# A change to a kernel

A Trainium2 kernel in raw Bass. Each change is traced through the code before it is run; then its result is given, and at the end why.

## The inputs

The reference program's inputs, by name, type and shape:

~~~text
L0_attn_x: float32 [2, 2048, 256]
L0_attn_Wq: float32 [256, 256]
L0_attn_bq: float32 [256]
L0_attn_Wk: float32 [256, 256]
L0_attn_bk: float32 [256]
L0_attn_Wv: float32 [256, 256]
L0_attn_bv: float32 [256]
L0_attn_Wo: float32 [256, 256]
L0_attn_bo: float32 [256]
L0_ffn_w1: float32 [8, 256, 128]
L0_ffn_b1: float32 [8, 128]
L0_ffn_w2: float32 [8, 128, 256]
L0_ffn_b2: float32 [8, 256]
L0_ffn_centroids: float32 [8, 256]
L0_ffn_w_route: float32 [8, 256]
L0_c: float32 [2, 256]
L0_wmod: float32 [256, 1536]
~~~

## The kernel

This version passes the check below. Parts that the changes do not touch are left out, as marked.

~~~python
import math
import concourse.bass as bass
from concourse import mybir
from contextlib import ExitStack
F32 = mybir.dt.float32
F32R = mybir.dt.float32r
ALU = mybir.AluOpType
ACT = mybir.ActivationFunctionType
AXX = mybir.AxisListType.X
P = 128
LN_EPS = 1e-5
DEN_EPS = 1e-6
NORM_EPS2 = 1e-24
GATE_MIN = 0.25
class Unit:
    def __init__(self, it, h, n_units, per_batch):
        self.it, self.h, self.n_units, self.per_batch = it, h, n_units, per_batch
    def plus(self, d):
        k = self.h + d
        return Unit(self.it + k // 2 if k // 2 else self.it, k % 2, self.n_units, self.per_batch)
    def __bool__(self):
        return not isinstance(self.it, int) or 0 <= 2 * self.it + self.h < self.n_units
    def nth(self, i):
        return isinstance(self.it, int) and 2 * self.it + self.h == i
    def count(self, n=1, c=0):
        return self.it * (2 * n) + (self.h * n + c)
    def tile(self, t):
        return self.it * 4 + (2 * self.h + t)
    def batch(self):
        return self.it // (self.per_batch // 2)
def wait(eng, sem, value):
    if isinstance(value, int) and value <= 0:
# ... lines 33 to 42 stand in the diff
    S, E = x.shape
    B = cT.shape[1]
    NE, _, HID = w1.shape
    NC = E // P
    NT = S // P
    NU = NT // 2
    UPB = NU // B
# ... lines 50 to 54 left out
    with ctx:
        def sb(name, shape, dt=F32):
            return ctx.enter_context(nc.sbuf_tensor(name, shape, dt))
        def skip(name, n_bytes):
            sb(name, [P, n_bytes // 4])
        def sem(name):
            return ctx.enter_context(nc.semaphore(name))
        def unit(u):
            return Unit(u // 2, u % 2, NU, UPB)
# ... lines 64 to 71 left out
        x_sb = sb("x_sb", [P, NT, E])
        q_sb = sb("q_sb", [P, NT, E])
        ident = sb("ident", [P, P])
        ones_r = sb("ones_r", [P, P], F32R)
        ones_f = ones_r[:, :].bitcast(F32)
# ... lines 77 to 86 left out
        early = sb("early", [P, NC * 6 * E])
        wmod_sb = early[:, :].rearrange("p (c n) -> p c n", c=NC)
        qz = early[:, 0:2 * E].rearrange("p (t e) -> p t e", t=2)
        wv_sb = early[:, 2 * E:4 * E].rearrange("p (c n) -> p c n", c=NC)
        kv_b = early[:, 4 * E:5 * E].rearrange("p (c n) -> p c n", c=NC)
# ... lines 92 to 99 stand in the diff
        mod_row = sb("mod_row", [P, B, 5, E])
        hid_pair = sb("hid_pair", [P, 2, NP * 4 * P], F32R)
# ... lines 102 to 130 stand in the diff
        w2_raw = w_raw[:, NE:2 * NE, :]
# ... lines 132 to 136 left out
        b2_r = sb("b2_r", [P, E], F32R)
# ... lines 138 to 142 left out
        SLOTS = 4
# ... lines 144 to 149 left out
        nat = sb("nat", [P, SLOTS, 2, E])
        nat_e = sb("nat_e", [P, 2, E])
        tr_f = sb("tr_f", [P, 2, NC, 2 * P])
        skip("ahead_of_tr", 192)
        tr_hi = sb("tr_hi", [P, 3, NC, 2 * P], F32R)
        tr_lo = sb("tr_lo", [P, 3, NC, 2 * P], F32R)
# ... lines 156 to 162 stand in the diff
        z = sb("z", [P, 2, NH])
# ... lines 164 to 173 left out
        gT_f = sb("gT_f", [4 * NE, 2, 2 * P])
        gT_r = sb("gT_r", [P, 2, 2 * P], F32R)
        bank = [ctx.enter_context(nc.psum_tensor(f"bank{i}", [P, 512], F32)) for i in range(8)]
# ... lines 177 to 182 stand in the diff
        scratch = bank[1][:, 2 * P + 8 * NE:]
        logit, second_of, g_sel = (
            scratch[:, 2 * i * NE:2 * (i + 1) * NE].rearrange("p (t e) -> p t e", t=2) for i in range(3))
        d_c = sem("d_c"); d_wmod = [sem(f"d_wmod{k}") for k in range(3)]; d_qk = [sem(f"d_qk{c}") for c in range(NC)]
# ... lines 187 to 199 left out
        w_hi_done = sem("w_hi_done"); w_hi_end = sem("w_hi_end"); w_ready = sem("w_ready")
# ... lines 201 to 211 stand in the diff
        e_st = sem("e_st"); e_stats = sem("e_stats"); e_eps = sem("e_eps"); e_pow = sem("e_pow")
# ... lines 213 to 223 left out
        def wait_alone(eng, met, on, value):
            wait(eng, on, value)
            if not isinstance(value, int):
                eng.sem_inc(met, 1)
# ... lines 228 to 233 left out
        def gated(p):
# ... lines 235 to 242 stand in the diff
            return any(u.nth(j) for j in range(2, 5))
        def weight_rows(i, part):
            if isinstance(i, int) and i >= NE:
                return w2_parts[part][:, i - NE:i - NE + 1, :]
            return w1_parts[part][:, bass.ds(i, 1), :]
        def slot_of(u):
            return u.count() % SLOTS
        def rstd_call(u):
# ... lines 251 to 261 stand in the diff
            return bank[1] if u.nth(0) else bank[0]
# ... lines 263 to 269 left out
        def _(sp):
# ... lines 271 to 276 left out
            def load_wmod(k):
                cols_k = slice(k * 2 * E, (k + 1) * 2 * E)
                sp.dma_start(wmod_sb[:, :, cols_k], wmod_chunks[:, :, cols_k]).then_inc(d_wmod[k], 16)
            load_x(0, 0)
            load_wmod(0)
            for c in range(NC):
# ... lines 283 to 288 stand in the diff
            load_x(1, 1)
            sp.dma_start(w1_raw[:, 0, :, :], w1[:, 0:P, :].rearrange("e p j -> p e j")).then_inc(d_w, 16)
# ... lines 291 to 299 stand in the diff
            sp.dma_start(mod_row[:, :, 4, :], mod_dram[:, 4, :].partition_broadcast(P)).then_inc(bo_got, 16)
            sp.wait_ge(modrow_step, 5)
            for g, k in enumerate(MOD_ROWS):
                sp.dma_start(mod_dram[:, k, :], mod_of[32 * g:32 * g + B, :]).then_inc(mod_put, 16)
# ... lines 304 to 309 stand in the diff
                             x_sb[:, bass.ds(u.tile(0), 2), :]).then_inc(y_out[u.h], 16)
            def put_gates(u):
                wait(sp, e_gT, u.count(1, 1))
                sp.dma_start(g_dram[u.h, :, :], gT_f[0:NE, u.h, :]).then_inc(g_put, 16)
# ... lines 314 to 336 left out
        def _(pool):
            gp = nc.gpsimd
# ... lines 339 to 348 left out
            pool.wait_ge(const_step, 4)
# ... lines 350 to 356 stand in the diff
                if not eps_made:
                    gp.tensor_scalar(neg_mean[:, of, :], mv[:, of, :, 0], -1.0, None, ALU.mult)
                    gp.tensor_scalar(var_eps[:, of, :], mv[:, of, :, 1], LN_EPS, None, ALU.add).then_inc(eps, 1)
                wait(pool, eps, made)
                gp.tensor_tensor(rstd[:, of, :], var_eps[:, of, :], halves, ALU.pow).then_inc(power, 1)
                wait(pool, power, made)
                gp.tensor_tensor(neg_mr[:, of, :], neg_mean[:, of, :], rstd[:, of, :], ALU.mult).then_inc(done, 1)
            def rstd_a(u, n=1):
                wait(pool, a_stats, u.count(1, n))
                wait(pool, a_xn, u.count(1, n - SLOTS))
# ... lines 367 to 390 stand in the diff
                gp.tensor_tensor(xt, xt, of_batch(mod_row[:, :, 4, :], u.batch()).to_broadcast([P, 2, E]), ALU.add)\
                  .then_inc(a_bo, 1)
            def step_a(u):
                if u.nth(UPB + 6):
# ... lines 395 to 406 stand in the diff
                    make_prod(unit(0))
# ... lines 408 to 513 left out
            for u in range(1, NU):
                step_a(unit(u))
                if u == UPB - 2:
# ... lines 517 to 536 stand in the diff
            ac.activation(bqk_r[0:1, :], bqk_raw[0:1, :], ACT.Copy).then_inc(bqk_ready, 1)
            def normalise(u):
# ... lines 539 to 546 stand in the diff
                wait(act, a_tp, u.count(1, 1))
                if u.plus(-2):
                    wait(act, a_lo, lo_calls(u.plus(-2)))
                tp = bank[5][:, :].rearrange(chunks, c=NC)
                for c in range(NC):
# ... lines 552 to 561 stand in the diff
            def negative_part(u, t):
                wait(act, a_qk, u.count(2, t + 1))
                ac.activation(e_sb[:, t, :], bank[2 + t][:, :], ACT.Relu, scale=-1.0).then_inc(a_neg, 1)
            def exp_qk(u, t):
                wait(act, a_neg, u.count(2, t + 1))
                ac.activation(e_sb[:, t, :], e_sb[:, t, :], ACT.Exp, scale=-1.0).then_inc(a_exp, 1)
            def keep_ksum_kv():
                act.wait_ge(f_ksum, B)
# ... lines 570 to 583 stand in the diff
            def hi_o(u):
# ... lines 585 to 605 left out
            def square(u):
                wait(act, e_h, u.count(1, 1))
                wait(act, e_rn, u.count(1, -1))
                for t in range(2):
                    ac.activation(xn[:, t, :], nat_e[:, t, :], ACT.Square,
                                  accum_out=h_n2[:, u.h, t:t + 1]).then_inc(e_sq, 1)
# ... lines 612 to 624 stand in the diff
                    hi_e(unit(0))
# ... lines 626 to 629 left out
                if u.nth(UPB + 6):
# ... lines 631 to 636 stand in the diff
                    cast_weights(u.count(1, 1))
# ... lines 638 to 647 left out
            for c, (tp_done, hf, hi) in enumerate(((a_tp_first, a_hf_first, a_hi_first), (a_tp, a_hf, a_hi))):
                act.wait_ge(tp_done, 1)
                ac.activation(tr_f[:, 0, c, :], bank[5 + c][:, 0:2 * P], ACT.Identity,
                              bias=mod_col[:, c, 0:1], scale=mod_col[:, 2 + c, 0:1]).then_inc(hf, 1)
# ... lines 652 to 657 stand in the diff
                    ac.activation(b2_t, b2_raw, ACT.Copy).then_inc(b2_split, 1)
                    act.wait_ge(warm_done, 1)
                else:
                    rows = slice(32 * (part - 1), 32 * (part - 1) + NE)
# ... lines 662 to 678 left out
            def step_e(u):
# ... lines 680 to 683 left out
# ... lines 684 to 690 stand in the diff
# ... lines 691 to 726 left out
        def _(pe):
            te = nc.tensor
            def mm3(out_ap, l_hi, l_lo, r_hi, r_lo, start, stop, shared=False):
                te.matmul(out_ap, l_hi, r_hi, start=start, stop=False, skip_group_check=shared)
                te.matmul(out_ap, l_hi, r_lo, start=False, stop=False, skip_group_check=shared)
                return te.matmul(out_ap, l_lo, r_hi, start=False, stop=stop, skip_group_check=shared)
# ... lines 733 to 739 left out
            def tp_first():
                pe.wait_ge(a_xn, 1)
                for c, done in enumerate((a_tp_first, a_tp)):
                    for t in range(2):
                        last = te.transpose(bank[5 + c][:, t * P:(t + 1) * P], nat[:, 0, t, c * P:(c + 1) * P], ident[:, :])
# ... lines 745 to 756 stand in the diff
                    if u.nth(0) and t == 0:
                        pe.wait_ge(a_hi if c else a_hi_first, 1)
                        pe.wait_ge(qk_ready, c + 1)
                        for w in (wqk_hi, wqk_lo):
                            te.matmul(bank[2][:, :], tr_hi[:, 0, c, 0:P], w[:, c, :], start=(c == 0 and w is wqk_hi), stop=False)
# ... lines 762 to 769 stand in the diff
                te.matmul(bank[2 + t][:, :], ones_r[:, :], bqk_r[:, :], start=False, stop=True).then_inc(a_qk, 1)
# ... lines 771 to 776 stand in the diff
                                         k_sb[:, u.h, t, :], start=(first_of_batch and t == 0 and c == 0),
# ... lines 778 to 790 stand in the diff
                    attend(unit(1))
# ... lines 792 to 797 stand in the diff
# ... lines 798 to 808 left out
                if u.plus(-1):
# ... lines 810 to 817 stand in the diff
                for c in range(NC):
                    last = te.matmul(bank[0][:, k * B:(k + 1) * B], wmod_sb[:, c, k * P:(k + 1) * P],
                                     c_silu[:, c, :], start=(c == 0), stop=(c == NC - 1))
# ... lines 821 to 833 stand in the diff
# ... lines 834 to 837 left out
            def sum_centroids():
                pe.wait_ge(cent_sq_ready, 1)
                pe.wait_ge(modcol_ready, 1)
                for c in range(NC):
                    last = te.matmul(bank[0][:, 0:NE], ones_f, cent_sq[:, c, :], start=(c == 0), stop=(c == NC - 1))
# ... lines 843 to 853 stand in the diff
# ... lines 854 to 863 left out
            def attend(u):
# ... lines 865 to 870 left out
                for t in range(2):
                    tok = slice(t * P, (t + 1) * P)
                    to = bank[0][:, t * E:(t + 1) * E]
# ... lines 874 to 882 left out
            def route(u):
# ... lines 884 to 891 left out
            def first(u, p):
# ... lines 893 to 897 left out
                if u.nth(0) and p == 0:
# ... lines 899 to 905 stand in the diff
                    for c in range(NC):
                        last = mm3(to, w1_hi[:, c, e, :], w1_lo[:, c, e, :], tr_hi[:, h, c, :], tr_lo[:, h, c, :],
                                   c == 0, c == NC - 1)
                last.then_inc(e_f1, 1)
            def second(u, p):
# ... lines 911 to 918 left out
                for t in range(2):
                    tok = slice(t * P, (t + 1) * P)
                    to = sums(u, t)
# ... lines 922 to 999 left out
        def _(dve):
# ... lines 1001 to 1029 left out
            def split_a(u):
                h = u.h
# ... lines 1032 to 1037 stand in the diff
            dve.wait_ge(c_exp_ready, 1)
            ve.tensor_scalar(c_den[:, :, :], c_exp[:, :, :], 1.0, None, ALU.add).then_inc(silu_step, 1)
            ve.bn_stats(stats[:, 0, 1, :], x_sb[:, 1, :]).then_inc(a_st, 1)
# ... lines 1041 to 1055 left out
            stats_a(u0.plus(1))
# ... lines 1057 to 1062 stand in the diff
            dve.wait_ge(d_small, 16 * N_SMALL)
            TT(cent_sq[:, :, :], route_raw[:, :, 0:NE], route_raw[:, :, 0:NE], ALU.mult).then_inc(cent_sq_ready, 1)
# ... lines 1065 to 1083 left out
            def mod_rows_read():
                dve.wait_ge(modrow_done, 1)
                ve.tensor_scalar(gate_sign, gates, 0.0, 2.0, ALU.is_ge, ALU.mult).then_inc(modrow_step, 1)
                for g in (2, 3):
                    rows = slice(32 * g, 32 * g + B)
# ... lines 1089 to 1098 left out
            def bias_o():
                dve.wait_ge(modrow_step, 5)
                TT(ga_bo, bo_raw, mod_of[0:B, :], ALU.mult).then_inc(bo_ready, 1)
            def feature_map(u, t):
                h = u.h
# ... lines 1104 to 1150 stand in the diff
                by_chunk = product[:, :].rearrange(chunks, c=NC)
                TT(by_chunk, by_chunk, mod_row[:, b:b + 1, 0, :].to_broadcast([P, NC, E]), ALU.mult).then_inc(f_m_read, 1)
# ... lines 1153 to 1259 left out
            def step_e(u):
# ... lines 1261 to 1303 left out
                if u and not at_end(u):
# ... lines 1305 to 1314 stand in the diff
            def ahead_of_norm(u):
# ... lines 1316 to 1318 left out
            def step_a(u):
# ... lines 1320 to 1323 left out
                if any(u.nth(j) for j in range(UPB + 5, UPB + 8)):
# ... lines 1325 to 1336 stand in the diff
                    add_attention(unit(1))
# ... lines 1338 to 1348 stand in the diff
                if u.nth(UPB + 4):
# ... lines 1350 to 1356 left out
                    modulate_e(unit(0))
# ... lines 1358 to 1365 stand in the diff
                    mod_rows_clip()
# ... lines 1367 to 1381 left out
def kernel(**inputs):
# ... lines 1383 to 1386 left out
    B, S, E = a["attn_x"].shape
    route = np.concatenate([a["ffn_centroids"].T, a["ffn_w_route"].T], axis=1)
# ... lines 1389 to 1396 stand in the diff
        "b2": np.concatenate([a["ffn_b2"], a["ffn_b2"]]),
        "cT": a["c"].T,
# ... lines 1399 to 1410 left out
~~~

## The check

Each version is built for the chip and then run in the instruction-level simulator with its race detector on. The run must end, and the outputs must be finite and agree with the reference within bounds. A version can fail by a data race, a semaphore race, a deadlock, NaN or inf, wrong values, a read of memory that it has not written, or a refusal by the build. The simulator fills memory that was never written with NaN and refuses most reads of bytes that still belong to an earlier tile.

## Change 1, to the kernel above

~~~diff
--- before.py
+++ after.py
@@ -33,10 +33,10 @@
         return
     eng.wait_ge(sem, value)
 HALVES = (0, 64)
-WARM = (24, 6)
+WARM = 24
 N_SMALL = 3
 MOD_ROWS = (0, 3, 1, 2)
-IN_HALVES = 8
+PLAIN = 3
 SINGLE_POWERS = 8
 BO_STEPS = (6, 8, 8, 10, 14, 15)
 def adaln_block(nc, x, wqkvT, rows, cols, woT, w1, w2, b2, cT, wmod, out):
@@ -92,8 +92,9 @@
         kv_m = early[:, 5 * E:6 * E].rearrange("p (c n) -> p c n", c=NC)
         n_prod = 2 * NH * (D + 1)
         prod = early[:, 6 * E:6 * E + n_prod].rearrange("p (k d) -> p k d", d=D + 1)
-        xk_sb = early[:, 6 * E + n_prod:6 * E + n_prod + NC * NC * (P + B)].rearrange(
-            "p (c k n) -> p c k n", c=NC, k=NC)
+        xk_sb = early[:, 6 * E + n_prod:6 * E + n_prod + NC * E].rearrange("p (c n) -> p c n", c=NC)
+        last_scaled_row = early[:, 0:2 * E]
+        wv_first = early[:, 4 * E:6 * E].rearrange("p (c n) -> p c n", c=NC)
         Z_AHEAD = 5
         z_ahead = early[:, 11 * E - Z_AHEAD * 2 * NH:11 * E].rearrange("p (u t h) -> p u t h", u=Z_AHEAD, t=2)
         mod_col = sb("mod_col", [P, 4, B])
@@ -102,29 +103,30 @@
         hid_hi, hid_lo = (hid_pair[:, i, :].rearrange("p (s j n) -> p s j n", s=NP, j=2) for i in range(2))
         setup_r = hid_pair[:, :, :].rearrange("p i n -> p (i n)")
         n_qk = NC * 2 * E
-        wqk_hi, wqk_lo = (setup_r[:, i * n_qk:(i + 1) * n_qk].rearrange("p (c n) -> p c n", c=NC) for i in range(2))
-        wqk_raw = q_sb[:, 0:NC * 2, :].rearrange("p (c k) e -> p c (k e)", c=NC)
+        wqk_parts = [setup_r[:, i * n_qk:(i + 1) * n_qk].rearrange("p (c n) -> p c n", c=NC) for i in range(4)]
+        wqk_hi, wqk_lo = wqk_parts[0:2]
+        fold_parts = [wqk_parts[2:4], wqk_parts[0:2]]
+        wqk_raw = q_sb[:, 12:12 + NC * 2, :].rearrange("p (c k) e -> p c (k e)", c=NC)
         m_hi = sb("m_hi", [P, B, NC, E], F32R)
         m_lo = sb("m_lo", [P, B, NC, E], F32R)
         skip("ahead_of_qz", 64)
         qz_hi = sb("qz_hi", [P, NC, E], F32R)
         qz_lo = sb("qz_lo", [P, NC, E], F32R)
         hid_g = sb("hid_g", [P, 2, 2, 2 * P])
-        k_sum = hid_g
+        last_row = hid_g[:, :, :, :].rearrange("p s j n -> p (s j n)")[:, 0:3 * E]
         g_bc = sb("g_bc", [P, NP, 2, 2 * P])
         setup_f = g_bc[:, :, :, :].rearrange("p s j n -> p (s j n)")
         bqk_raw, bo_raw = setup_f[0:33, 0:2 * E], setup_f[0:B, 2 * E:3 * E]
         b2_raw = setup_f[0:NE, 3 * E:4 * E]
         mod_of = setup_f[:, 4 * E:5 * E]
-        bqk_t = setup_r[0:33, 2 * n_qk:2 * n_qk + 2 * E]
-        b2_t = setup_r[0:NE, 2 * n_qk + 2 * E:2 * n_qk + 3 * E]
+        b2_t = setup_f[0:NE, 5 * E:6 * E].bitcast(F32R)
+        bqk_t = setup_f[0:33, 6 * E:8 * E].bitcast(F32R)
         gate_sign, gate_abs, gate_size = (q_sb[0:64, 8 + k, :] for k in range(3))
         skip("ahead_of_bqk", 128)
         bqk_r = sb("bqk_r", [P, 2 * E], F32R)
         cols_sb = sb("cols_sb", [P, NC * 2 * NE + NC + NE])
         route_raw = cols_sb[:, 0:NC * 2 * NE].rearrange("p (c n) -> p c n", c=NC)
-        bv_sb = cols_sb[:, NC * 2 * NE:NC * 2 * NE + NC]
-        b1_sb = cols_sb[:, NC * 2 * NE + NC:]
+        b1_sb = cols_sb[:, NC * 2 * NE:NC * 2 * NE + NE]
         wo_sb = sb("wo_sb", [P, NC, E])
         w_raw = q_sb[:, NT - 2 * NE:NT, :]
         w1_raw = w_raw[:, 0:NE, :].rearrange("p (c g) (k j) -> p c (g k) j", c=NC, k=E // HID)
@@ -156,7 +158,7 @@
         e_sb = sb("e_sb", [P, 2, 2 * E])
         k_sb = sb("k_sb", [P, 2, 2, E])
         y_g = k_sb[:, 1, :, :]
-        bv_all = sb("bv_all", [P, NC, B])
+        last_scale = sb("last_scale", [P, NC * B])
         ksum_row = sb("ksum_row", [P, B, E])
         ga_bo = ksum_row[0:B, 0, :]
         den = sb("den", [P, 2, NH])
@@ -177,6 +179,9 @@
         chunks = "p (c n) -> p c n"
         mod_dram = nc.dram_tensor("mod_dram", (B, 5, E), F32, kind="Internal").ap()
         g_dram = nc.dram_tensor("g_dram", (2, NE, 2 * P), F32, kind="Internal").ap()
+        folded = [q_sb[:, 4:4 + NC * 2, :].rearrange("p (c k) e -> p c (k e)", c=NC), tr_f.rearrange("p h c n -> p h (c n)")]
+        c_sum = nat_e[0:B, :, :].rearrange("p t e -> p (t e)")
+        cv_sum, bv_raw = gT_f[0:B, 0, :], gT_f[0:B, 1, :]
         xn = bank[7][:, :].rearrange("p (t e) -> p t e", t=2)
         lgT = bank[1][0:4 * NE, 0:2 * P]
         lg = bank[1][:, 2 * P:2 * P + 8 * NE].rearrange("p (t k) -> p t k", t=2)
@@ -201,11 +206,16 @@
         a_bo = sem("a_bo")
         bqk_step = sem("bqk_step"); qk_hi_end = sem("qk_hi_end"); bqk_ready = sem("bqk_ready")
         a_st = sem("a_st"); a_eps = sem("a_eps"); a_stats = sem("a_stats"); a_pow = sem("a_pow"); a_rstd = sem("a_rstd")
+        a_one = sem("a_one"); d_last = sem("d_last"); d_bv = sem("d_bv")
+        c_made = sem("c_made"); c_kept = sem("c_kept"); scale_made = sem("scale_made")
+        scale_kept = sem("scale_kept"); row_scaled = sem("row_scaled"); folded_made = sem("folded_made")
+        fold_hi = sem("fold_hi"); fold_lo = sem("fold_lo"); d_fold = [sem(f"d_fold{b}") for b in range(B)]
+        cv_made = sem("cv_made"); cv_kept = sem("cv_kept"); v_row = sem("v_row"); v_folded = sem("v_folded"); d_vfold = sem("d_vfold")
         a_tp_first = sem("a_tp_first"); a_hf_first = sem("a_hf_first"); a_hi_first = sem("a_hi_first")
-        a_xn = sem("a_xn"); a_tp = sem("a_tp"); a_hf = sem("a_hf"); a_hi = sem("a_hi"); a_hi_end = sem("a_hi_end"); a_lo = sem("a_lo")
+        a_xn = sem("a_xn"); a_tp = sem("a_tp"); a_hf = sem("a_hf"); a_hi = sem("a_hi"); a_lo = sem("a_lo")
         a_qk = sem("a_qk"); a_exp = sem("a_exp"); a_neg = sem("a_neg")
-        a_fm = sem("a_fm"); a_kst = sem("a_kst"); a_kv = sem("a_kv"); f_acc = sem("f_acc"); f_shift = sem("f_shift"); f_kvt = sem("f_kvt"); f_bv = sem("f_bv")
-        f_ksum = sem("f_ksum"); f_ksrow = sem("f_ksrow"); f_step = sem("f_step"); f_kvm = sem("f_kvm")
+        a_fm = sem("a_fm"); a_kv = sem("a_kv"); f_acc = sem("f_acc"); f_kvt = sem("f_kvt")
+        f_ksum = sem("f_ksum"); f_ksrow = sem("f_ksrow"); f_kvm = sem("f_kvm")
         f_m = sem("f_m"); f_m_hi = sem("f_m_hi"); f_m_read = sem("f_m_read"); f_ready = sem("f_ready")
         o_prod = sem("o_prod"); o_den = sem("o_den"); o_z = sem("o_z"); o_qz = sem("o_qz"); o_tp = sem("o_tp")
         o_hi = sem("o_hi"); o_lo = sem("o_lo"); o_y = sem("o_y"); o_x1 = sem("o_x1")
@@ -235,8 +245,10 @@
             return bank[2 + p][:, :] if p == NP - 1 else hid_g[:, p % 2, :, :].rearrange("p j n -> p (j n)")
         def sums(u, t):
             return bank[7 * t][:, 0:E] if u.nth(NU - 1) else bank[6][:, t * E:(t + 1) * E]
-        def cast_late(u):
-            return any(u.nth(j) for j in range(UPB + 1, NU))
+        def plain(u):
+            return any(u.nth(j) for j in range(PLAIN))
+        def weights_of(u):
+            return wqk_parts[0:2] if plain(u) else fold_parts[u.batch()]
         def weights_late(u):
             return any(u.nth(j) for j in range(UPB + 1, UPB + 4))
         def weights_ahead(u):
@@ -251,11 +263,13 @@
             return u if u < SINGLE_POWERS else SINGLE_POWERS + (u - SINGLE_POWERS) // 2
         def lo_calls(u, t=1):
             k = u.count()
-            return 2 * k + t + 1 if k < IN_HALVES else IN_HALVES + k + 1
+            return 2 * k + t + 1 if k < PLAIN else PLAIN + k + 1
         def xk_bank(b):
             return bank[6 if b else 4][:, :]
         def kvt(b, c):
-            return bank[6][:, E + c * P:E + (c + 1) * P] if b else bank[1][:, c * (P + B):(c + 1) * (P + B)]
+            return bank[6][:, E + c * P:E + (c + 1) * P] if b else bank[1][:, c * P:(c + 1) * P]
+        def last_feature(n):
+            return ident[:, P - 1:P].to_broadcast([P, n])
         def z_of(u):
             return next((z_ahead[:, j, :, :] for j in range(Z_AHEAD) if u.nth(j)), z[:, :, :])
         def norm_bank(u):
@@ -283,6 +297,7 @@
                 sp.dma_start(wqk_raw[:, c, :], wqkvT[c * P:(c + 1) * P, 0:2 * E]).then_inc(d_qk[c], 16)
                 if c == 0:
                     load_x(0, 1)
+            sp.dma_start(last_row, wqkvT[E - 1, :].partition_broadcast(P)).then_inc(d_last, 16)
             load_wmod(1)
             load_wmod(2)
             load_x(1, 0)
@@ -291,9 +306,15 @@
             sp.dma_start(w1_raw[:, 1, :, :], w1[:, P:2 * P, :].rearrange("e p j -> p e j")).then_inc(d_w, 16)
             sp.dma_start(w2_raw, w2.rearrange("e p d -> p e d")).then_inc(d_w, 16)
             sp.dma_start(wo_sb[:, :, :], woT.rearrange("(c p) n -> p c n", p=P)).then_inc(d_wo, 16)
+            def put_rows(b):
+                sp.wait_ge(c_kept, 1)
+                sp.wait_ge(folded_made, NC * (b + 1))
+                sp.dma_start(folded[b][P - 1:P, 1, :], c_sum[b:b + 1, :]).then_inc(d_fold[b], 16)
             for it in range(2, NU // 2):
                 load_x(it, 0)
                 load_x(it, 1)
+                if it == 2:
+                    put_rows(0)
             sp.wait_ge(bo_ready, 1)
             sp.dma_start(mod_dram[:, 4, :], ga_bo).then_inc(bo_put, 16)
             sp.wait_ge(bo_put, 16)
@@ -304,6 +325,11 @@
             sp.wait_ge(mod_put, 16 * len(MOD_ROWS))
             sp.dma_start(mod_row[:, :, 0:4, :], mod_dram[:, 0:4, :].partition_broadcast(P)).then_inc(mod_got, 16)
             sp.dma_start(wv_sb, wqkvT[:, 2 * E:3 * E].rearrange("(c p) n -> p c n", p=P)).then_inc(d_wv, 16)
+            put_rows(1)
+            sp.wait_ge(cv_kept, 1)
+            sp.wait_ge(v_folded, B)
+            for b, to in enumerate((wv_first, wv_sb)):
+                sp.dma_start(to[P - 1:P, 1, :], cv_sum[b:b + 1, :]).then_inc(d_vfold, 16)
             def store(u):
                 wait(sp, e_y, u.count(1, 1))
                 sp.dma_start(out_tiles[:, bass.ds(u.tile(0), 2), :],
@@ -350,7 +376,10 @@
             gp.affine_select(out=heads, in_=heads, compare_op=ALU.is_ge, fill=0.0,
                              base=D - 1, pattern=[[D, P // D], [0, D]], channel_multiplier=-1)\
               .then_inc(const_ready, 1)
-            gp.memset(k_sum[:, :, :, :], 0.0).then_inc(a_kst, 1)
+            gp.memset(nat[:, PLAIN, :, E - 1:E], 1.0).then_inc(a_one, 1)
+            def one_for_last(u):
+                wait(pool, a_tp, u.count(1, 1))
+                gp.memset(nat[:, slot_of(u), :, E - 1:E], 1.0).then_inc(a_one, 1)
             def make_rstd(made, i, n, eps, power, done, eps_made=False):
                 of = slice(i, i + n)
                 halves = minus_half[:, 0:2 * n].rearrange("p (i t) -> p i t", t=2)
@@ -367,24 +396,23 @@
                 make_rstd(rstd_call(u.count()) + 1, slot_of(u), n, a_eps, a_pow, a_rstd)
             def split_lo(u):
                 h = u.h
-                if cast_late(u):
-                    wait(pool, a_hi_end, u.count(1, 1) - (UPB + 1))
-                else:
-                    wait(pool, a_hi, u.count(1, 1))
+                wait(pool, a_hi, u.count(1, 1))
                 wait(pool, a_qk, u.count(2, -2))
-                for t in range(2) if u.count() < IN_HALVES else (None,):
-                    tok = slice(None) if t is None else slice(t * P, (t + 1) * P)
+                for t in range(2):
+                    tok = slice(t * P, (t + 1) * P)
                     gp.tensor_tensor(tr_lo[:, h, :, tok], tr_f[:, h, :, tok], tr_hi[:, h, :, tok].bitcast(F32),
                                      ALU.subtract).then_inc(a_lo, 1)
+            def low_folded(b, c):
+                pool.wait_ge(fold_hi, NC * b + c + 1)
+                gp.tensor_tensor(fold_parts[b][1][:, c, :], folded[b][:, c, :], fold_parts[b][0][:, c, :].bitcast(F32),
+                                 ALU.subtract).then_inc(fold_lo, 1)
             def split_weights_lo(i):
-                pool.wait_ge(w_hi_end, i + 1)
+                if i < 3 or UPB + 1 <= i <= UPB + 3:
+                    pool.wait_ge(w_hi_end, i + 1 if i < 3 else 3 + i - UPB)
+                else:
+                    pool.wait_ge(w_hi_done, i + 1 - 3 - 3 * (i > UPB + 3))
                 gp.tensor_tensor(weight_rows(i, 1), w_raw[:, i:i + 1, :], weight_rows(i, 0).bitcast(F32), ALU.subtract)\
                   .then_inc(w_ready, 1)
-            def add_ksum(u):
-                b = u.batch()
-                wait(pool, a_fm, u.count(2, 2))
-                wait_alone(pool, met_g, a_kst, u.count(1, 1))
-                gp.tensor_tensor(k_sum[:, b, :, :], k_sum[:, b, :, :], k_sb[:, u.h, :, :], ALU.add).then_inc(a_kst, 1)
             def add_bo(u):
                 wait_alone(pool, met_g, a_xn, u.count(1, 1))
                 xt = x_sb[:, bass.ds(u.tile(0), 2), :]
@@ -395,12 +423,20 @@
                     rstd_e(unit(0))
                 if any(u.nth(j) for j in range(SINGLE_POWERS - 2)):
                     rstd_a(u.plus(2))
-                if u.plus(1):
+                if plain(u):
+                    one_for_last(u)
+                if plain(u.plus(1)):
                     split_lo(u.plus(1))
-                if u.plus(-1):
-                    add_ksum(u.plus(-1))
+                if u.nth(1):
+                    for c in range(NC):
+                        low_folded(0, c)
+                if u.nth(5):
+                    for c in range(NC):
+                        low_folded(1, c)
                 if weights_ahead(u):
                     split_weights_lo(u.count(1, -2))
+                if u.plus(-3):
+                    split_weights_lo(u.count())
                 if u.nth(UPB + 2):
                     pool.wait_ge(f_ksrow, 1)
                     gp.memset(prod[:, :, D:D + 1], DEN_EPS)
@@ -517,20 +553,20 @@
                     normalise_centroids()
             norm_e(u0)
             make_qz(unit(2))
-            add_ksum(unit(NU - 1))
             pipeline(gp, step_e, -1, 6, NU - 6)
         @block.scalar
         def _(act):
             ac = nc.scalar
             act.dma_start(c_sb[:, :, :], cT.rearrange("(c p) b -> p c b", p=P)).then_inc(d_c, 16)
-            act.dma_start(bqk_raw[0:1, :], rows[:, 0:2 * E]).then_inc(d_bias, 16)
+            act.dma_start(bqk_raw[0:B, :], rows[0, 0:2 * E].partition_broadcast(B)).then_inc(d_bias, 16)
             act.dma_start(bqk_raw[32:33, :], rows[:, 0:2 * E]).then_inc(d_bias, 16)
             act.wait_ge(d_c, 16)
             ac.activation(c_exp[:, :, :], c_sb[:, :, :], ACT.Exp, scale=-1.0).then_inc(c_exp_ready, 1)
-            small = [(bo_raw, rows[0, 2 * E:3 * E].partition_broadcast(B)), (cols_sb[:, :], cols), (b2_raw, b2[0:NE, :])]
+            small = [(bo_raw, rows[0, 2 * E:3 * E].partition_broadcast(B)), (cols_sb[:, 0:NC * 2 * NE + NE], cols), (b2_raw, b2[0:NE, :])]
             assert len(small) == N_SMALL
             for to, of in small:
                 act.dma_start(to, of).then_inc(d_small, 16)
+            act.dma_start(bv_raw, rows[0, 3 * E:4 * E].partition_broadcast(B)).then_inc(d_bv, 16)
             act.wait_ge(zero_rows, 1)
             act.wait_ge(d_bias, 32)
             ac.activation(bqk_t[32:33, :], bqk_raw[32:33, :], ACT.Copy).then_inc(bqk_step, 1)
@@ -539,8 +575,9 @@
                 i = slot_of(u)
                 wait(act, a_rstd, rstd_call(u.count()) + 1)
                 wait(act, a_kv, u.count(1, 1 - SLOTS))
+                n = E if plain(u) else E - 1
                 for t in range(2):
-                    last = ac.activation(nat[:, i, t, :], x_sb[:, u.tile(t), :], ACT.Identity,
+                    last = ac.activation(nat[:, i, t, 0:n], x_sb[:, u.tile(t), 0:n], ACT.Identity,
                                          bias=neg_mr[:, i, t:t + 1], scale=rstd[:, i, t:t + 1])
                 last.then_inc(a_xn, 1)
             def modulate(u, b):
@@ -552,10 +589,28 @@
                     last = ac.activation(tr_f[:, u.h, c, :], tp[:, c, :], ACT.Identity,
                                          bias=of_batch(mod_col[:, c, :], b), scale=of_batch(mod_col[:, 2 + c, :], b))
                 last.then_inc(a_hf, 1)
-            def cast_activations(u):
-                wait(act, a_hf, u.count(1, 1))
+            def cast_transposed(u):
+                wait(act, a_tp, u.count(1, 1))
                 wait(act, a_qk, u.count(2, -2))
-                ac.activation(tr_hi[:, u.h, :, :], tr_f[:, u.h, :, :], ACT.Copy).then_inc(a_hi_end, 1)
+                ac.activation(tr_hi[:, u.h, :, :].rearrange("p c n -> p (c n)"), bank[5][:, :], ACT.Copy).then_inc(a_hi, 1)
+            def scale_last_row(b):
+                act.wait_ge(d_last, 16)
+                act.wait_ge(scale_kept, 1)
+                wait(act, folded_made, NC * b)
+                ac.activation(last_scaled_row, last_row[:, 0:2 * E], ACT.Identity,
+                              scale=last_scale[:, b:b + 1]).then_inc(row_scaled, 1)
+            def scale_last_value_row():
+                act.wait_ge(folded_made, NC * B)
+                for b in range(B):
+                    last = ac.activation(last_scaled_row[:, b * E:(b + 1) * E], last_row[:, 2 * E:3 * E], ACT.Identity,
+                                         scale=last_scale[:, b:b + 1])
+                last.then_inc(v_row, 1)
+            def cast_folded(b, c):
+                act.wait_ge(folded_made, NC * b + c + 1)
+                if c == NC - 1:
+                    act.wait_ge(d_fold[b], 16)
+                wait(act, a_qk, 2 * PLAIN * b)
+                ac.activation(fold_parts[b][0][:, c, :], folded[b][:, c, :], ACT.Copy).then_inc(fold_hi, 1)
             def cast_weights(i):
                 act.wait_ge(d_w, 48)
                 ac.activation(weight_rows(i, 0), w_raw[:, i:i + 1, :], ACT.Copy).then_inc(w_hi_end, 1)
@@ -570,14 +625,11 @@
                 act.wait_ge(f_kvt, NC * B)
                 ac.activation(ksum_row[:, 1, :], bank[6][:, 0:E], ACT.Copy)
                 ac.activation(kv_b[:, :, :].rearrange("p c n -> p (c n)"), bank[6][:, E:2 * E], ACT.Copy).then_inc(f_ksrow, 1)
-            def scale_xk(b):
+            def keep_xk(b):
                 act.wait_ge(a_kv, UPB * (b + 1))
-                wait(act, f_kvm, b)
-                for c in range(NC):
-                    last = ac.activation(xk_sb[:, c, :, 0:P],
-                                         xk_bank(b)[:, c * E:(c + 1) * E].rearrange("p (k n) -> p k n", k=NC), ACT.Identity,
-                                         scale=mod_col[:, 2 + c, b:b + 1])
-                last.then_inc(f_acc, 1)
+                wait(act, f_ksum, b)
+                wait(act, f_kvt, NC * b)
+                ac.activation(xk_sb[:, :, :].rearrange("p c n -> p (c n)"), xk_bank(b), ACT.Copy).then_inc(f_acc, 1)
             def hi_m(b, product):
                 act.wait_ge(f_m_read, b + 1)
                 ac.activation(m_hi[:, b, :, :].rearrange("p c n -> p (c n)"), product[:, :], ACT.Copy).then_inc(f_m_hi, 1)
@@ -612,13 +664,13 @@
             def step_a(u):
                 if u.nth(UPB + 4):
                     hi_m(0, bank[1])
+                if u.nth(UPB + 1):
+                    keep_xk(0)
                 negative_part(u, 0)
-                if u.nth(UPB + 1):
-                    scale_xk(0)
-                if u.plus(1):
+                if plain(u.plus(1)):
                     modulate(u.plus(1), u.plus(1).batch())
-                if u.plus(1) and cast_late(u.plus(1)):
-                    cast_activations(u.plus(1))
+                elif u.plus(1):
+                    cast_transposed(u.plus(1))
                 exp_qk(u, 0)
                 if u.nth(NU - 1):
                     square(unit(0))
@@ -631,6 +683,16 @@
                     hi_o(unit(1))
                 if u.plus(2):
                     normalise(u.plus(2))
+                if u.nth(1):
+                    for c in range(NC):
+                        cast_folded(0, c)
+                if u.nth(3):
+                    scale_last_row(1)
+                if u.nth(5):
+                    for c in range(NC):
+                        cast_folded(1, c)
+                if u.nth(6):
+                    scale_last_value_row()
                 if u.nth(UPB + 4):
                     hi_o(unit(0))
                 if u.plus(1) and weights_late(u.plus(1)):
@@ -652,6 +714,7 @@
                 act.wait_ge(hf, 1)
                 ac.activation(tr_hi[:, 0, c, :], tr_f[:, 0, c, :], ACT.Copy).then_inc(hi, 1)
             normalise(u0.plus(1))
+            scale_last_row(0)
             def split_b2_hi(part):
                 if part == 0:
                     act.wait_ge(d_small, 16 * N_SMALL)
@@ -684,7 +747,7 @@
                 if u.nth(0):
                     keep_ksum_kv()
                 if u.nth(-1):
-                    scale_xk(1)
+                    keep_xk(1)
                 if u.plus(3):
                     hi_o(u.plus(3))
                 if u:
@@ -745,12 +808,20 @@
                     last.then_inc(done, 1)
             def tp_a(u):
                 wait(pe, a_xn, u.count(1, 1))
-                wait(pe, a_hf, u.count(1, 0))
+                if plain(u.plus(-1)):
+                    wait(pe, a_hf, u.count(1, 0))
+                else:
+                    wait(pe, a_lo, lo_calls(u.plus(-1)))
+                if u.nth(PLAIN):
+                    pe.wait_ge(a_one, 1)
                 transposes(nat[:, slot_of(u), :, :], bank[5]).then_inc(a_tp, 1)
             def qk(u, t):
                 h = u.h
                 if not u.nth(0) or t:
                     wait(pe, a_lo, lo_calls(u, t))
+                if t == 0 and (u.nth(PLAIN) or u.nth(UPB)):
+                    pe.wait_ge(fold_lo, NC * (u.batch() + 1))
+                w_hi, w_lo = weights_of(u)
                 tok = slice(t * P, (t + 1) * P)
                 wait(pe, a_fm, u.count(2, t - 1))
                 for c in range(NC):
@@ -762,8 +833,12 @@
                         pe.wait_ge(a_lo, c + 1)
                         te.matmul(bank[2][:, :], tr_lo[:, 0, c, 0:P], wqk_hi[:, c, :], start=False, stop=False)
                         continue
-                    mm3(bank[2 + t][:, :], tr_hi[:, h, c, tok], tr_lo[:, h, c, tok],
-                        wqk_hi[:, c, :], wqk_lo[:, c, :], c == 0, False)
+                    last = mm3(bank[2 + t][:, :], tr_hi[:, h, c, tok], tr_lo[:, h, c, tok],
+                        w_hi[:, c, :], w_lo[:, c, :], c == 0, not plain(u) and c == NC - 1)
+                    if not plain(u) and c == NC - 1:
+                        last.then_inc(a_qk, 1)
+                if not plain(u):
+                    return
                 if u.nth(0) and t == 0:
                     pe.wait_ge(ones_ready, 1)
                     pe.wait_ge(bqk_ready, 2)
@@ -771,6 +846,8 @@
             def xk(u):
                 b, first_of_batch, last_of_batch = u.batch(), u.nth(0) or u.nth(UPB), u.nth(UPB - 1) or u.nth(NU - 1)
                 wait(pe, a_fm, u.count(2, 2))
+                if plain(u):
+                    wait(pe, a_one, u.count(1, 2))
                 for t in range(2):
                     for c in range(NC):
                         last = te.matmul(xk_bank(b)[:, c * E:(c + 1) * E], nat[:, slot_of(u), t, c * P:(c + 1) * P],
@@ -778,13 +855,19 @@
                                          stop=(last_of_batch and t == 1), skip_group_check=True)
                 last.then_inc(a_kv, 1)
             def kv_of(b, c):
-                pe.wait_ge(d_wv, 16)
+                pe.wait_ge(d_vfold, 16 * B)
                 pe.wait_ge(f_acc, b + 1)
-                pe.wait_ge(f_shift, 1)
+                values = wv_sb if b else wv_first
                 for k in range(NC):
-                    last = te.matmul(kvt(b, c), wv_sb[:, k, c * P:(c + 1) * P], xk_sb[:, k, c, 0:P if b else P + B],
+                    last = te.matmul(kvt(b, c), values[:, k, c * P:(c + 1) * P], xk_sb[:, k, c * P:(c + 1) * P],
                                      start=(k == 0), stop=(k == NC - 1))
                 last.then_inc(f_kvt, 1)
+            def value_constants():
+                pe.wait_ge(d_wv, 16)
+                pe.wait_ge(c_kept, 1)
+                for c in range(NC):
+                    last = te.matmul(bank[1][0:B, 0:E], mod_col[:, c, :], wv_sb[:, c, :], start=(c == 0), stop=(c == NC - 1))
+                last.then_inc(cv_made, 1)
             def step_a(u):
                 qk(u, 0)
                 if u.nth(NU - 1):
@@ -792,6 +875,8 @@
                     tp_e(unit(0))
                 if u.plus(1):
                     tp_a(u.plus(1))
+                if u.nth(6):
+                    value_constants()
                 if u.nth(UPB + 1):
                     sum_k(0, bank[0][:, 0:E])
                 if u.nth(UPB + 2):
@@ -810,8 +895,9 @@
                     xk(u.plus(-1))
             u0 = unit(0)
             pe.wait_ge(zero_first, 1)
-            for _ in range(WARM[0]):
-                te.matmul(bank[3][:, 0:E], b2_r[:, 0:P], b2_r[:, :], start=True, stop=True)
+            for _ in range(WARM):
+                last = te.matmul(bank[3][:, 0:E], b2_r[:, 0:P], b2_r[:, :], start=True, stop=True)
+            last.then_inc(warm_done, 1)
             pe.wait_ge(d_wmod[0], 16)
             pe.wait_ge(silu_ready, 1)
             for k in range(4):
@@ -821,13 +907,16 @@
             last.then_inc(modcol_done, 1)
             pe.wait_ge(const_ready, 1)
             tp_first()
-            for _ in range(WARM[1]):
-                last = te.matmul(bank[3][:, 0:E], b2_r[:, 0:P], b2_r[:, :], start=True, stop=True)
-            last.then_inc(warm_done, 1)
+            pe.wait_ge(modcol_ready, 1)
+            te.matmul(bank[7][:, 0:B], last_feature(P), mod_col[:, 3, :], start=True, stop=True).then_inc(scale_made, 1)
+            for c in range(NC):
+                last = te.matmul(bank[1][0:B, :], mod_col[:, c, :], wqk_raw[:, c, :], start=(c == 0), stop=(c == NC - 1))
+            last.then_inc(c_made, 1)
             def mod_rows():
                 pe.wait_ge(d_wmod[1], 16)
                 pe.wait_ge(d_wmod[2], 16)
                 pe.wait_ge(wide_ready, 1)
+                pe.wait_ge(scale_kept, 1)
                 for c in range(NC):
                     for g, k in enumerate(MOD_ROWS):
                         last = te.matmul(bank[7][32 * g:32 * (g + 1), 0:E], c_wide[:, c, :],
@@ -843,11 +932,9 @@
                 last.then_inc(cent_done, 1)
             step_a(unit(1))
             def sum_k(b, to):
-                pe.wait_ge(a_kst, UPB * (b + 1) + 1)
+                pe.wait_ge(f_acc, b + 1)
                 pe.wait_ge(cent_n2_ready, 1)
-                for t in range(2):
-                    last = te.matmul(to, ones_f, k_sum[:, b, t, :], start=(t == 0), stop=(t == 1))
-                last.then_inc(f_ksum, 1)
+                te.matmul(to, last_feature(P), xk_sb[:, 1, :], start=True, stop=True).then_inc(f_ksum, 1)
             def make_m(b, to):
                 pe.wait_ge(d_wo, 16)
                 pe.wait_ge(f_kvm, b + 1)
@@ -899,7 +986,7 @@
                     pe.wait_ge(w_ready, NU)
                     pe.wait_ge(a_fm, 2 * NU - 1)
                 if u.nth(0) and p == NP - 1:
-                    pe.wait_ge(a_hf, NU)
+                    pe.wait_ge(a_lo, PLAIN + NU)
                 for j in range(2):
                     e = 2 * p + j
                     to = bank[2 + p][:, 2 * P * j:2 * P * (j + 1)]
@@ -1032,6 +1119,30 @@
                 wait(dve, a_hf, u.count(1, 1))
                 wait(dve, a_qk, u.count(2, -2))
                 ve.tensor_copy(tr_hi[:, h, :, :], tr_f[:, h, :, :]).then_inc(a_hi, 1)
+            def low_transposed(u):
+                wait(dve, a_hi, u.count(1, 1))
+                wait(dve, a_qk, u.count(2, -2))
+                TT(tr_lo[:, u.h, :, :].rearrange("p c n -> p (c n)"), bank[5][:, :],
+                   tr_hi[:, u.h, :, :].rearrange("p c n -> p (c n)").bitcast(F32), ALU.subtract).then_inc(a_lo, 1)
+            def fold(b, c):
+                dve.wait_ge(row_scaled, b + 1)
+                if b:
+                    dve.wait_ge(a_lo, 2 * PLAIN)
+                ve.scalar_tensor_tensor(folded[b][:, c, :], wqk_raw[:, c, :], mod_col[:, 2 + c, b:b + 1], last_scaled_row,
+                                        ALU.mult, ALU.subtract).then_inc(folded_made, 1)
+            def keep_c():
+                dve.wait_ge(c_made, 1)
+                TT(c_sum, bank[1][0:B, :], bqk_raw[0:B, :], ALU.add).then_inc(c_kept, 1)
+            def keep_value_constants():
+                dve.wait_ge(cv_made, 1)
+                dve.wait_ge(d_bv, 16)
+                TT(cv_sum, bank[1][0:B, 0:E], bv_raw, ALU.add).then_inc(cv_kept, 1)
+            def fold_values(b):
+                dve.wait_ge(v_row, 1)
+                for c in range(NC):
+                    last = ve.scalar_tensor_tensor((wv_sb if b else wv_first)[:, c, :], wv_sb[:, c, :], mod_col[:, 2 + c, b:b + 1],
+                                                   last_scaled_row[:, b * E:(b + 1) * E], ALU.mult, ALU.subtract)
+                last.then_inc(v_folded, 1)
             u0 = unit(0)
             dve.wait_ge(x_in[0], 16)
             ve.bn_stats(stats[:, 0, 0, :], x_sb[:, 0, :])
@@ -1057,6 +1168,8 @@
             eps_a(u0.plus(1))
             dve.wait_ge(qk_hi_end, 1)
             low_weights(1)
+            dve.wait_ge(scale_made, 1)
+            ve.tensor_copy(last_scale[:, 0:B], bank[7][:, 0:B]).then_inc(scale_kept, 1)
             for c, hi in enumerate((a_hi_first, a_hi)):
                 dve.wait_ge(hi, 1)
                 TT(tr_lo[:, 0, c, :], tr_f[:, 0, c, :], tr_hi[:, 0, c, :].bitcast(F32), ALU.subtract).then_inc(a_lo, 1)
@@ -1104,47 +1217,30 @@
                 wait(dve, a_exp, u.count(2, t + 1))
                 if t == 0:
                     wait(dve, a_kv, u.count(1, -1))
-                    wait(dve, a_kst, u.count(1, 0))
+                    if u.nth(2):
+                        dve.wait_ge(fold_lo, NC)
+                    if u.nth(6):
+                        dve.wait_ge(folded_made, NC * B)
                 ve.scalar_tensor_tensor(q_sb[:, u.tile(t), :], bank[2 + t][:, 0:E], 1.0, e_sb[:, t, 0:E],
                                         ALU.add, ALU.max)
                 ve.scalar_tensor_tensor(k_sb[:, h, t, :], bank[2 + t][:, E:2 * E], 1.0, e_sb[:, t, E:2 * E],
                                         ALU.add, ALU.max).then_inc(a_fm, 1)
-            def keep_shifts():
-                dve.wait_ge(modcol_ready, 1)
-                for c in range(NC):
-                    last = ve.tensor_copy(xk_sb[:, c, :, P:], mod_col[:, c:c + 1, :].to_broadcast([P, NC, B]))
-                last.then_inc(f_shift, 1)
             def split_weights(u):
                 i = u.count()
                 dve.wait_ge(d_w, 48)
-                src = w_raw[:, i:i + 1, :]
-                hi = weight_rows(i, 0)
-                if weights_late(u):
-                    wait(dve, w_hi_end, 3 + u.count(1, 1) - (UPB + 1))
-                else:
-                    ve.tensor_copy(hi, src).then_inc(w_hi_done, 1)
-                    wait(dve, w_hi_done, i + 1 - 3 - 3 * (i > UPB + 3))
-                TT(weight_rows(i, 1), src, hi.bitcast(F32), ALU.subtract).then_inc(w_ready, 1)
+                if not weights_late(u):
+                    ve.tensor_copy(weight_rows(i, 0), w_raw[:, i:i + 1, :]).then_inc(w_hi_done, 1)
             def keep_ksum(b, sums):
                 dve.wait_ge(f_ksum, b + 1)
                 ve.tensor_copy(ksum_row[:, b, :], sums).then_inc(f_ksrow, 1)
-            def mask_kv(b, c):
-                dve.wait_ge(f_ksrow, b + 1)
-                dve.wait_ge(f_kvt, NC * b + c + 1)
-                made = kv_b[:, c, :] if b else kvt(b, c)[:, 0:P]
-                ve.scalar_tensor_tensor(kv_b[:, c, :], ksum_row[:, b, c * P:(c + 1) * P], bv_all[:, c, b:b + 1],
-                                        made, ALU.mult, ALU.add).then_inc(f_step, 1)
-            def shift_bias():
-                dve.wait_ge(f_kvt, NC)
-                for c in range(NC):
-                    last = TT(bv_all[:, c, :], kvt(0, c)[:, P:], bv_sb[:, c:c + 1].to_broadcast([P, B]), ALU.add)
-                last.then_inc(f_bv, 1)
-                dve.wait_ge(f_bv, 1)
             def place_kv(b):
-                dve.wait_ge(f_step, NC * (b + 1))
-                wait(dve, f_m, b)
+                dve.wait_ge(f_kvt, NC * (b + 1))
+                if b:
+                    dve.wait_ge(f_ksrow, B)
+                    dve.wait_ge(f_m, b)
                 mask = head_mask[:, :].rearrange("p (o n) -> p o n", o=1).to_broadcast([P, NC, P])
-                TT(kv_m, kv_b, mask, ALU.mult).then_inc(f_kvm, 1)
+                made = kv_b if b else bank[1][:, 0:E].rearrange(chunks, c=NC)
+                TT(kv_m, made, mask, ALU.mult).then_inc(f_kvm, 1)
             def scale_m(b, product):
                 dve.wait_ge(f_m, b + 1)
                 dve.wait_ge(mod_got, 16)
@@ -1305,10 +1401,7 @@
                     lo_hid(u, NP - 1)
                 if u.plus(5) and not u.nth(-1):
                     denominators(u.plus(5))
-                if u.nth(2):
-                    mask_kv(1, 0)
                 if u.nth(3):
-                    mask_kv(1, 1)
                     place_kv(1)
                 if u.nth(4):
                     scale_m(1, bank[7])
@@ -1325,12 +1418,12 @@
                     denominators(u.plus(-3 - UPB))
                 if u.plus(-3):
                     split_weights(u)
-                if u.nth(UPB):
-                    dve.wait_ge(w_ready, UPB + 1)
-                if u.nth(NU - 1):
-                    dve.wait_ge(w_ready, NU)
-                if u.plus(1) and not cast_late(u.plus(1)):
+                if plain(u.plus(1)):
                     split_a(u.plus(1))
+                elif u.plus(1):
+                    low_transposed(u.plus(1))
+                if u.count() >= UPB:
+                    dve.wait_ge(w_ready, 2 * (u.count() - UPB) + 2)
                 feature_map(u, 0)
                 if u.nth(NU - 1):
                     lo_e(unit(0))
@@ -1338,11 +1431,7 @@
                 feature_map(u, 1)
                 if u.nth(UPB + 1):
                     keep_ksum(0, bank[0][:, 0:E])
-                    keep_shifts()
                 if u.nth(UPB + 2):
-                    shift_bias()
-                    mask_kv(0, 0)
-                    mask_kv(0, 1)
                     place_kv(0)
                 if u.nth(UPB + 3):
                     scale_m(0, bank[1])
@@ -1358,8 +1447,20 @@
                 for k in ahead_of_norm(u.count()):
                     stats_a(unit(k))
             stats_a(unit(2))
+            keep_c()
             for u in range(NU):
                 step_a(unit(u))
+                if u == 0:
+                    for c in range(NC):
+                        fold(0, c)
+                if u == 4:
+                    for c in range(NC):
+                        fold(1, c)
+                if u == 6:
+                    keep_value_constants()
+                if u == 7:
+                    for b in range(B):
+                        fold_values(b)
                 if u == 1:
                     mod_rows_read()
                 if u == 2:
@@ -1389,8 +1490,8 @@
     given = {
         "x": a["attn_x"].reshape(B * S, E),
         "wqkvT": np.concatenate([a["attn_Wq"].T, a["attn_Wk"].T, a["attn_Wv"].T], axis=1),
-        "rows": np.concatenate([a["attn_bq"], a["attn_bk"], a["attn_bo"]]).reshape(1, 3 * E),
-        "cols": np.concatenate([route[:P], route[P:], a["attn_bv"].reshape(2, P).T, a["ffn_b1"].T], axis=1),
+        "rows": np.concatenate([a["attn_bq"], a["attn_bk"], a["attn_bo"], a["attn_bv"]]).reshape(1, 4 * E),
+        "cols": np.concatenate([route[:P], route[P:], a["ffn_b1"].T], axis=1),
         "woT": a["attn_Wo"].T,
         "w1": a["ffn_w1"],
         "w2": a["ffn_w2"],
~~~

### Trace

1. Hunks in order.
 - Constants: `WARM` 24, `IN_HALVES` out, `PLAIN = 3` in.
 - Views: `xk_sb` shrinks. `last_scaled_row` = early 0:2E, `wv_first` = early 4E:6E. `wqk_parts` cuts `hid_pair` in four, and `fold_parts` chooses by batch. `wqk_raw` moves to q_sb tiles 12–15. `b2_t`/`bqk_t` move to g_bc. `folded` uses q_sb tiles 4–7 and tr_f.
 - Semaphores: `a_one`, `d_last`, `c_made`, `scale_made`, `fold_hi`, `fold_lo` and others are added; `a_hi_end`, `a_kst`, `f_shift`, `f_step`, `f_bv` go.
 - SP: loads `last_row`; `put_rows` and `cv_sum` DMAs.
 - Pool: ones in the last feature of nat, `low_folded`, all weight low parts; `add_ksum` removed.
 - ACT: `cast_transposed`, `scale_last_row`, `cast_folded`, `keep_xk`.
 - PE: constants into banks 7 and 1, folded weights, a new `sum_k`, `value_constants`.
 - DVE: `low_transposed`, `fold`, `fold_values`, `keep_c`, simpler `place_kv`.
 - Host: `rows` and `cols` repacked.

2. Sizes. The printed uses fit B=2, NU=16, UPB=8, NE=8, E=256, NC=2, NP=4. `n_qk` = 1024, so four parts are 4096, exactly `hid_pair` (2·4·512). g_bc is 2048 = 8E, so `bqk_t` at 6E:8E fits.

3. Algebra. Normalised features sum to zero, so the last one can be replaced by 1 if each row subtracts the scaled last row and the last row becomes shift·W + bias. `fold` does `ALU.mult, ALU.subtract`, and `put_rows` writes partition 127 of chunk 1. `xk` with the ones gives the k sum in row 127, which `last_feature(P)` selects. The values are consistent.

4. The ones. Pool's first memset fills slot 3. `one_for_last(u)` fills slots 0–2 after `a_tp` ≥ u+1. `xk` for u=0,1,2 waits `a_one` ≥ 2,3,4, which matches Pool's increments. Units from 3 on write only `0:n` with n = E-1. Closed.

5. Does `scale_last_row(0)` overwrite live wmod? Early 0:2E is chunk 0, c=0, read only by the mod_col matmuls. The write waits `scale_kept`, fed by `scale_made`, a PE matmul behind `modcol_ready`. `mod_rows` reads other columns. It is ordered.

6. Does `keep_c` read `bqk_raw` before its DMA lands? ACT waits `d_bias` 32 before normalise(u0), so `a_xn` 1 carries that to `tp_first`, then `c_made`, then DVE. This holds. For `wqk_raw` under `c_made` PE prints no `d_qk` wait; whether `modcol_ready` or `a_xn` comes behind it lies in lines left out, so it remains open.

7. Overwrites of q_sb. feature_map(2) writes tiles 4,5 after `fold_lo` ≥ 2. feature_map(6) writes 12,13 after `folded_made` ≥ 4, and c_made was already waited for. From u=8, tiles 2u, 2u+1 hold w_raw rows 2u-16, 2u-15, behind `w_ready` ≥ 2u-14. At u=15 that is 16. Pool's i=15 waits `w_hi_done` 16-6=10, and DVE makes 6 (i=3..8) + 4 (12..15) = 10, the last of them before its own wait. No cycle shows there.

8. `fold_parts[1]` overwrites the plain weights. `cast_folded(1, c)` waits `a_qk` 6, which is units 0–2 complete. `low_folded` follows through `fold_hi`. Good.

9. Two semaphores that have two producers: `a_hi` and `a_lo`. `a_hi`: ACT makes 1, DVE's split_a makes 2 and 3, ACT's cast_transposed(3) makes 4. Can ACT's 4 come before DVE's 3? Pool's split_lo(2) waits `a_hi` ≥ 3 and makes `a_lo` 5; qk(2,0) waits 5; tp_a(3) follows; cast_transposed(3) waits `a_tp` ≥ 4. Ordered.

10. `a_lo`: DVE makes 1,2 (unit 0). Pool makes 3,4 (unit 1) and 5,6 (unit 2, t=0 then t=1). DVE's `low_transposed(3)` makes the next one. Formerly Pool made every one after unit 0. `qk(2,1)` waits `lo_calls(2,1)` = 2·2+1+1 = 6, meaning Pool's t=1 half. What must happen before DVE's increment for unit 3?
 - `wait(dve, a_hi, u.count(1, 1))` is 4, from ACT, which waits `a_tp` ≥ 4 and `a_qk` ≥ 4.
 - `a_tp` 4 is PE's tp_a(3) in step_a(2), issued after qk(2,0) and before qk(2,1). Because plain(2) holds, it takes the `a_hf` ≥ 3 branch, not the `a_lo` branch, plus `a_one` ≥ 1.
 - qk(2,0) waits only `a_lo` ≥ 5.
 So this chain contains Pool's fifth increment but not its sixth.

11. Does another path order Pool's t=1 half before it? After split_lo(2), Pool signals `fold_lo` and then, in step_a(2), `a_rstd` for unit 4 and `a_one`. DVE waits `fold_lo` in feature_map(2, 0), which step_a(2) runs after `low_transposed(u.plus(1))`. ACT's normalise(4) comes after cast_transposed(3). xk(2) is later still. ACT's normalise(3) needs rstd_a(3), issued before split_lo(2). None supplies the order. The left-out opening of DVE's step_a shows nothing either way.

12. Consequence: with Pool at 5, DVE's subtract for unit 3 may raise `a_lo` to 6, and PE's wait for 6 passes while tr_lo half t=1 of unit 2 is unwritten. The Trainium skill (big picture page) says engines run in parallel and synchronise only through semaphores, so Pool's delay is not bounded by DVE's chain. In time Pool would normally be first, so the values would probably be right; yet the wait can be met by two unordered increments.

13. Later `a_lo` waits: tp_a(4) and qk(3) wait 7, which needs all of the first six plus DVE's for unit 3. The final 19 = 6 + 13 agrees. Only the wait for 6 is ambiguous.

14. Remaining. kv_m and kv_b over `wv_first` follow `f_kvt`. `fold_values` follows `cv_made`. `fold(1)` writes tr_f after `a_lo` 6, by then implied through the `fold_lo` wait in feature_map(2,0). `d_vfold` is waited at its full 32. `mod_rows` waits `scale_kept` before bank 7. No deadlock appears in the printed lines.

15. Weighing. The strongest fault is `a_lo` at the plain-to-folded boundary: Pool's sixth increment and DVE's first for unit 3 are concurrent, and PE's wait for 6 accepts either. The missing `d_qk` wait is a weaker, undecided data-race candidate. A semaphore race is the forecast.

Verdict before the run: it fails with a semaphore race (chance of passing: 14 in 100).

### Result

The version failed with a data race.

~~~text
RaceCondition: Single-core race (core 0)
READ(q_sb) without proper synchronization with prior op WRITE(q_sb) that updates d_qk0 to 16, but this READ only waited on d_qk0 >= 0. The prior op is SDMA packets on HWDGE queue of SP (qSPDynamicHW) engines 0,1,2,3,4,5,6,7,8,9,10,11,12,13,14,15 (#2 on engine 0).
Prior Instruction I-54 :  SP DMACopy out=[dt.float32@q_sb_set+3072:[[8192, 128], [1, 512]]] in=[dt.float32@in_wqkvT_set:[[768, 128], [1, 512]]] queue=qSPDynamicHW mode=Copy oob_is_err=True cce_op=AluOpType.bypass single_packet=False ant_dge_precooked=True  update:S[d_qk0]+=16
Current Instruction I-2050 :  PE Matmult out=[dt.float32@bank1_set:[[512, 2], [1, 512]]] in=[dt.float32@q_sb_set+3072:[[8192, 128], [1, 512]], dt.float32@mod_col_set:[[8, 128], [1, 2]]] start_tensor_calc=True stop_tensor_calc=False tile_size=(128, 32) tile_position=(0, 0) 
~~~

## Trying a fix

Step 6 named the missing `d_qk` wait and left it open: I-2050 under `c_made` reads `wqk_raw` chunk 0, written by I-54, with `d_qk0` waited only to 0. Each chunk needs its wait for 16. Steps 10 to 12 found another missing wait, before DVE's `a_lo` for unit 3.

~~~diff
--- before.py
+++ after.py
@@ -911,4 +911,5 @@
             te.matmul(bank[7][:, 0:B], last_feature(P), mod_col[:, 3, :], start=True, stop=True).then_inc(scale_made, 1)
             for c in range(NC):
+                pe.wait_ge(d_qk[c], 16)
                 last = te.matmul(bank[1][0:B, :], mod_col[:, c, :], wqk_raw[:, c, :], start=(c == 0), stop=(c == NC - 1))
             last.then_inc(c_made, 1)
@@ -1121,4 +1122,6 @@
                 ve.tensor_copy(tr_hi[:, h, :, :], tr_f[:, h, :, :]).then_inc(a_hi, 1)
             def low_transposed(u):
+                if u.nth(PLAIN):
+                    dve.wait_ge(a_lo, 2 * PLAIN)
                 wait(dve, a_hi, u.count(1, 1))
                 wait(dve, a_qk, u.count(2, -2))
~~~

PE now reads each chunk of `wqk_raw` only after its load has landed. The DVE wait for `a_lo` 6 puts the seventh increment after Pool's sixth, so PE's wait for 6 becomes safe. Pool reaches both halves of `split_lo(unit(2))` from work that DVE has already issued, so no cycle is expected. No count or space changes. The main risk is another fault that this early data race hid, in a change of many new orderings. Chance of passing: 66 in 100.

The patched version passed the check.

The run confirms that the patched version passes the check; it was not run on a chip. The `d_qk` waits cure the reported race and keep the change. The need for the `a_lo` hunk rests on the trace's reading of the printed lines and not on a run. It gives up overlap of DVE's unit 3 subtract with Pool's second half of unit 2. A separate semaphore for the folded units' low parts would keep that overlap.

## Why change 1 failed

The rule comes from the Trainium skill's DMA page: only the full 16 means that all data has landed. Before the change, the printed PE code read only the converted `wqk_hi` and `wqk_lo`, behind `qk_ready`. On a chip nothing orders the raw read either, so stale bytes could enter `c_sum` and then the folded last row. Whether the DMA would usually win there is not run.

The trace in hindsight. Step 6 reached the place and then left it open, on the chance that `modcol_ready` or `a_xn` carried the order; step 15 ranked it "a weaker, undecided data-race candidate". The printed lines leaned the other way. SP issues `load_wmod(0)` before the weight loop, and the mod_col matmuls wait only `d_wmod[0]` and `silu_ready`. PE's own `qk_ready` wait stands later, in `qk(u0, 0)`. The read also comes in setup, ahead of units 2 and 3, so a run meets it before the `a_lo` fault; step 15's forecast of a semaphore race named the later one.

Steps 10 to 12 hold on recount. An increment that a wait did not count is safe when it is ordered after the wait, or after the increments that the wait counted; the printed lines give DVE's unit 3 increment neither order. No run shows that fault, since the first stopped earlier and the patched version already has DVE wait for `a_lo` 6 in `low_transposed`.

To carry over. When a change adds a read of a DMA's destination, here by an engine that formerly read only the converted copy, find that engine's own wait on the DMA's full count, or a chain of waits that leads back to it, before the read. Where none is printed, rank the early read above a later count ambiguity.
